# A change to a kernel

A Trainium2 kernel in raw Bass. Each change is traced through the code before it is run; then its result is given, and at the end why.

## The inputs

From the reference program:

~~~python
kernel_name = 'mk_adaln_ffn_d1_seqx_r4_737d5c'
~~~

The reference program's inputs, by name, type and shape:

~~~text
x: float32 [8, 256, 512]
cond_2048: float32 [8, 512]
L0_cond_W_emb: float32 [512, 1024]
L0_cond_b_emb: float32 [1024]
L0_cond_g_norm: float32 [512]
L0_cond_W_qkv: float32 [512, 1536]
L0_cond_g_q: float32 [32]
L0_cond_g_k: float32 [32]
L0_cond_W_out: float32 [512, 512]
L0_ffn_down_w: float32 [512, 256]
L0_ffn_down_b: float32 [256]
L0_ffn_up_w: float32 [256, 512]
L0_ffn_up_b: float32 [512]
L0_ffn_router_w: float32 [512, 8]
L0_ffn_router_b: float32 [8]
L0_ffn_shared_w1: float32 [256, 256]
L0_ffn_shared_b1: float32 [256]
L0_ffn_shared_w2: float32 [256, 256]
L0_ffn_shared_b2: float32 [256]
L0_ffn_core_w: float32 [512, 512]
L0_ffn_core_b: float32 [512]
L0_ffn_e0_w1: float32 [256, 256]
L0_ffn_e0_b1: float32 [256]
L0_ffn_e0_w2: float32 [256, 256]
L0_ffn_e0_b2: float32 [256]
L0_ffn_e1_w1: float32 [256, 512]
L0_ffn_e1_b1: float32 [512]
L0_ffn_e1_w2: float32 [512, 256]
L0_ffn_e1_b2: float32 [256]
L0_ffn_e2_w1: float32 [256, 768]
L0_ffn_e2_b1: float32 [768]
L0_ffn_e2_w2: float32 [768, 256]
L0_ffn_e2_b2: float32 [256]
L0_ffn_e3_w1: float32 [256, 1024]
L0_ffn_e3_b1: float32 [1024]
L0_ffn_e3_w2: float32 [1024, 256]
L0_ffn_e3_b2: float32 [256]
L0_ffn_e4_w1: float32 [256, 256]
L0_ffn_e4_b1: float32 [256]
L0_ffn_e4_w2: float32 [256, 256]
L0_ffn_e4_b2: float32 [256]
L0_ffn_e5_w1: float32 [256, 512]
L0_ffn_e5_b1: float32 [512]
L0_ffn_e5_w2: float32 [512, 256]
L0_ffn_e5_b2: float32 [256]
L0_ffn_e6_w1: float32 [256, 768]
L0_ffn_e6_b1: float32 [768]
L0_ffn_e6_w2: float32 [768, 256]
L0_ffn_e6_b2: float32 [256]
L0_ffn_e7_w1: float32 [256, 1024]
L0_ffn_e7_b1: float32 [1024]
L0_ffn_e7_w2: float32 [1024, 256]
L0_ffn_e7_b2: float32 [256]
~~~

## The kernel

This version passes the check below. Parts that the changes do not touch are left out, as marked.

~~~python
from contextlib import ExitStack
import concourse.bass as bass
from concourse import mybir
ALU = mybir.AluOpType
ACT = mybir.ActivationFunctionType
AX = mybir.AxisListType
F32 = mybir.dt.float32
F32R = mybir.dt.float32r
BF16 = mybir.dt.bfloat16
I32 = mybir.dt.int32
U32 = mybir.dt.uint32
P = 128
HID = [256, 512, 768, 1024, 256, 512, 768, 1024]
HEADS = 16
# ... lines 15 to 17 left out
class Sem:
    def __init__(self, sem):
        self.sem, self.count = sem, 0
    def inc(self, ins, by=1):
        ins.then_inc(self.sem, by)
        self.count += by
        return self.count
def adaln_moe_program(nc, a, out):
    x, cond = a["x"], a["cond"]
    NB, SEQ, D = x.shape
    L = a["down_w"].shape[1]
    E = len(HID)
    NT = NB * SEQ // P
    TB = SEQ // P
    KC = D // P
    LC = L // P
    DH = D // HEADS
    HG = 4
    LAG = 6
    NG = HEADS // HG
# ... lines 38 to 40 left out
    B0 = [sum(NBK[:e]) for e in range(E + 1)]
    NEB = B0[E]
    MAXB = max(NBK)
    ST = 2 * P
    REGION = NB * SEQ + ST
    MAXT = 2 * NB * SEQ // ST + E
    RING = 9
# ... lines 48 to 54 stand in the diff
    slots_dram = nc.dram_tensor("slots_scratch", [E * REGION, L], F32).ap()
    y_dram = nc.dram_tensor("y_scratch", [(MAXT + 1) * ST, L], F32).ap()
    ght_dram = nc.dram_tensor("ght_scratch", [P, NB, LC * SEQ], F32).ap()
    with ExitStack() as top:
        def sbt(name, shape, dt=F32, ctx=top):
            return ctx.enter_context(nc.sbuf_tensor(name, shape, dt))
        def sem(name):
            return top.enter_context(nc.semaphore(name))
        bank = {n: top.enter_context(nc.psum_tensor("ps_" + n, [P, 512], F32))
                for n in ("mm", "t0", "t1", "s0", "s1", "a0", "a1", "pv")}
        b_t, b_s, b_a = (bank["t0"], bank["t1"]), (bank["s0"], bank["s1"]), (bank["a0"], bank["a1"])
        b_mm, b_pv = bank["mm"], bank["pv"]
        resid = sbt("resid", [P, NT, D])
        ident = sbt("ident", [P, P])
        logits = sbt("logits", [P, NT, E])
        onehot = sbt("onehot", [P, 2, NT, E])
        slotf = sbt("slotf", [P, 2, NT])
# ... lines 72 to 74 left out
        slot_idx = sbt("slot_idx", [P, 2, NT], U32)
        gh_tok = sbt("gh_tok", [P, TB, L])
        before = sbt("before", [P, P], BF16)
# ... lines 78 to 83 left out
        v_chosen, e_rank, v_slot, d_slots = sem("v_chosen"), sem("e_rank"), sem("v_slot"), sem("d_slots")
# ... lines 85 to 91 left out
        def place(dve, b, ranks_at):
            def step(ins):
                dve.wait_ge(v_step.sem, v_step.inc(ins))
            dve.wait_ge(e_rank, b + 1)
            step(dve.tensor_tensor(rank[:], ranks_at[:, 0:TB * E].rearrange("p (t e) -> p t e", e=E),
                                   region0[:].unsqueeze(1).to_broadcast([P, TB, E]), ALU.add))
            tiles = slice(b * TB, (b + 1) * TB)
            for k in range(2):
                v_step.inc(dve.tensor_tensor(picked_slot[:, k, :, :], onehot[:, k, tiles, :], rank[:], ALU.mult))
# ... lines 101 to 112 left out
        with ExitStack() as ph:
            def sb(name, shape, dt=F32):
                return sbt(name, shape, dt, ph)
# ... lines 116 to 122 left out
            xs = sb("xs", [P, KC * SEQ])
            xt = pair("xt", [P, KC, SEQ])
            qkraw = sb("qkraw", [P, 4, D])
            sq = sb("sq", [P, 2, D])
            q_tok = sb("q_tok", [P, TB, HEADS, QW], F32R)
            k_tok = sb("k_tok", [P, TB, HEADS, QW], F32R)
            stacks = sb("stacks", [P, 8, 512], F32R)
            att = sb("att", [P, 4, 512])
            v_tok = sb("v_tok", [P, TB, HEADS, VW])
            o_tok = xs[:].rearrange("p (t d) -> p t d", d=D)
            top8 = sb("top8", [P, TB, 8])
# ... lines 134 to 142 stand in the diff
            rs_b = sb("rs_b", [P, 4 * HEADS])
            ssx = sb("ssx", [P, NT])
            rx = sb("rx", [P, NT])
            cond_row = sb("cond_row", [NB, D])
            condT = sb("condT", [P, KC, NB])
            bemb_col = sb("bemb_col", [P, 2 * KC])
            gnorm_col = sb("gnorm_col", [P, KC])
            aff_scale = sb("aff_scale", [P, KC, NB])
            aff_shift = sb("aff_shift", [P, KC, NB])
            gqk = sb("gqk", [P, DH])
            gk_b = sb("gk_b", [P, DH])
            down_bias = sb("down_bias", [P, L])
            router_bias = sb("router_bias", [P, E])
            oT = stacks[:, 0:2, :], stacks[:, 2:4, :]
            yT = stacks[:, 4:6, :], stacks[:, 6:8, :]
            gyT = oT
            o_f, y_f = att[:, 0:2, :], att[:, 2:4, :]
            gy_f = o_f
# ... lines 161 to 172 stand in the diff
            d_ght = sem("d_ght")
            p_const = sem("p_const")
            pc = Sem(p_const)
            v_wsplit, a_wsplit = Sem(sem("v_wsplit")), Sem(sem("a_wsplit"))
            a_ssx = sem("a_ssx")
            e_condT, e_ada = sem("e_condT"), sem("e_ada")
            v_condT, v_ada = sem("v_condT"), sem("v_ada")
            v_xs, e_xT, a_xaff, v_xT = sem("v_xs"), sem("e_xT"), sem("a_xaff"), sem("v_xT")
            e_qkv, a_mm = sem("e_qkv"), sem("a_mm")
# ... lines 182 to 188 stand in the diff
                sem("e_yT"), sem("v_y"), sem("a_yhi"), sem("v_ylo"), sem("a_gy"), sem("a_gyhi"), sem("v_gylo"))
            e_down, v_h, a_gh, e_router, v_logits = sem("e_down"), sem("v_h"), sem("a_gh"), sem("e_router"), sem("v_logits")
            d_yzero = sem("d_yzero")
            e_core, v_core, e_ghT, a_ghT = sem("e_core"), sem("v_core"), sem("e_ghT"), sem("a_ghT")
            parts = []
            wq_dram = a["w_qkv"].rearrange("(c p) n -> p c n", p=P)
            for c in range(KC):
                parts.append((wq_dram[:, c, :], [w[:, c, :] for w in w_qkv], 3 * D))
            for w, name in ((w_out, "w_out"), (w_core, "core_w"), (w_down, "down_w")):
                n = a[name].shape[1]
                dram = a[name].rearrange("(c p) n -> p c n", p=P)
                parts.append((dram, [t[:].rearrange("p c n -> p (c n)") for t in w], KC * n))
            NPART = len(parts)
            def stage_of(n):
                return stage[n % 2 if n < KC else 0]
# ... lines 204 to 210 stand in the diff
                sp.dma_start(resid[:, 0:TB, :], xt_dram[:, 0:TB, :]).then_inc(d_x[0], 16)
                with nc.allow_non_contiguous_dma(reason="columns of biases and gains"):
                    sp.dma_start(bemb_col[:], a["b_emb"].rearrange("(c p) -> p c", p=P)).then_inc(d_small, 16)
                    sp.dma_start(gnorm_col[:], a["g_norm"].rearrange("(c p) -> p c", p=P)).then_inc(d_small, 16)
                    sp.dma_start(w_router[:], a["router_w"].rearrange("(c p) n -> p c n", p=P)).then_inc(d_small, 16)
                    sp.dma_start(gqk[:], a["g_q"].partition_broadcast(P)).then_inc(d_small, 16)
                    sp.dma_start(gk_b[:], a["g_k"].partition_broadcast(P)).then_inc(d_small, 16)
# ... lines 218 to 250 left out
                sp.wait_ge(p_const, P_ZEROS)
                sp.dma_start(y_dram.rearrange("(n p) d -> p n d", p=P),
                             gh_tok[:, 0, :].unsqueeze(1).to_broadcast([P, (MAXT + 1) * ST // P, L])).then_inc(d_yzero, 16)
                for b in range(NB):
                    sp.wait_ge(a_ghT, b + 1)
                    sp.dma_start(ght_dram[:, b, :], ght).then_inc(d_ght, 16)
                sp.wait_ge(d_ght, 16 * NB)
                sp.wait_ge(d_yzero, 16)
            @block.gpsimd
            def _(pool):
                pc.inc(pool.memset(ident[:], 0.0))
# ... lines 262 to 271 stand in the diff
                                 allow_small_or_imprecise_dtypes=True))
                pc.inc(pool.memset(chosen_sum[:, 0, :], 0.0))
# ... lines 274 to 281 stand in the diff
                            pool.wait_ge(v_ss, 4 * b + n - 1)
                        if n == 1 and b >= 2:
                            pool.wait_ge(d_ght, 16 * (b - 1))
                        pool.tensor_tensor(sq[:, n % 2, :], qkraw[:, n, :], qkraw[:, n, :], ALU.mult).then_inc(p_sq, 1)
                        if n % 2 == 0:
                            if n == 0 and b == 0:
                                pool.wait_ge(v_ada, 2)
                            pool.wait_ge(p_sq, 4 * b + n + 1)
                            q = qkraw[:, n, :].rearrange("p (h d) -> p h d", d=DH)
# ... lines 291 to 296 stand in the diff
                def row_squares(b):
                    act.wait_ge(d_x[b], 16)
                    for t in range(TB):
                        i = b * TB + t
                        if i >= 8:
                            act.wait_ge(a_ssx, i - 7)
                        act.activation(stacks[:, i % 8, :], resid[:, i, :], ACT.Square,
                                       accum_out=ssx[:, i:i + 1]).then_inc(a_ssx, 1)
                def split_hi(n):
                    act.wait_ge(d_w[n % 2], 16 * (n // 2 + 1))
                    _, (hi, _), size = parts[n]
                    a_wsplit.inc(act.activation(hi, stage_of(n)[:, 0:size], ACT.Copy))
                def x_affine(b):
                    for c in range(KC):
                        src = (b_t[1], b_a[1])[c // 2][:, (c % 2) * SEQ:(c % 2 + 1) * SEQ]
                        if c % 2 == 0:
                            act.wait_ge(e_xT, 2 * b + c // 2 + 1)
                        if c == 0:
                            act.wait_ge(e_xT, 2 * b + 2)
                        act.activation(xs[:, c * SEQ:(c + 1) * SEQ], src, ACT.Identity,
                                       bias=aff_shift[:, c, b:b + 1], scale=aff_scale[:, c, b:b + 1]).then_inc(a_xaff, 1)
                def copy_chunk(b, n):
                    act.wait_ge(e_qkv, 6 * b + n + 1)
                    if n < 4:
                        act.activation(qkraw[:, n, :], b_mm[:], ACT.Copy).then_inc(a_mm, 1)
                    else:
                        act.activation(v_tok[:, n - 4, :, 0:DH], b_mm[:].rearrange("p (h d) -> p h d", d=DH),
                                       ACT.Copy).then_inc(a_mm, 1)
# ... lines 325 to 334 stand in the diff
                row_squares(0)
                for n in range(W_QKV_PARTS):
                    split_hi(n)
                row_squares(1)
                act.wait_ge(v_ada, 1)
                x_affine(0)
                act.wait_ge(v_wsplit.sem, W_QKV_PARTS)
# ... lines 342 to 349 left out
                act.wait_ge(p_const, P_VONES)
                copy_chunk(0, 4)
                copy_chunk(0, 5)
                q_hi(0, range(4))
                row_squares(4)
                row_squares(5)
                split_hi(W_CORE_PARTS)
                row_squares(6)
                row_squares(7)
                x_affine(1)
                act.wait_ge(v_wsplit.sem, NPART)
                for b in range(NB):
                    for s in range(HEADS + LAG):
                        if s < HEADS and s % 2 == 0:
                            ev_T(b, s)
                        if s < HEADS and s % HG == HG - 1 and b + 1 < NB:
                            copy_chunk(b + 1, s // HG)
                        if s >= LAG:
                            exp(b, s - LAG)
                    for i in range(2):
                        act.wait_ge(e_oT, 2 * b + i + 1)
                        act.activation(o_f[:, i, :], b_t[i][:], ACT.Copy).then_inc(a_of, 1)
# ... lines 372 to 374 left out
                    for i in range(2):
                        act.wait_ge(v_y, 2 * b + i + 1)
                        act.activation(yT[0][:, i, :], y_f[:, i, :], ACT.Copy).then_inc(a_yhi, 1)
                    for i in range(2):
                        act.activation(gy_f[:, i, :], y_f[:, i, :], ACT.Gelu).then_inc(a_gy, 1)
                    for i in range(2):
                        act.wait_ge(a_gy, 2 * b + i + 1)
                        act.activation(gyT[0][:, i, :], gy_f[:, i, :], ACT.Copy).then_inc(a_gyhi, 1)
                    if b + 1 < NB:
                        q_hi(b + 1, (2, 3))
                        copy_chunk(b + 1, 5)
                    for t in range(TB):
                        act.wait_ge(v_h, 2 * b + t + 1)
                        act.activation(gh_tok[:, t, :], gh_tok[:, t, :], ACT.Gelu).then_inc(a_gh, 1)
                    if b + 2 < NB:
                        x_affine(b + 2)
                    act.wait_ge(e_ghT, b + 1)
                    if b >= 1:
                        act.wait_ge(d_ght, 16 * b)
                    act.activation(ght, b_t[0][:], ACT.Copy).then_inc(a_ghT, 1)
            @block.vector
            def _(dve):
                def step(ins):
                    dve.wait_ge(v_step.sem, v_step.inc(ins))
                def rsqrt(dst, tmp, src, mean_over):
                    step(dve.tensor_scalar(src, src, 1.0 / mean_over, EPS, ALU.mult, ALU.add))
                    step(dve.tensor_single_scalar(tmp.bitcast(I32), src.bitcast(I32), 1, ALU.logical_shift_right))
                    step(dve.tensor_scalar(dst.bitcast(I32), tmp.bitcast(I32), -1, 0x5F3759DF, ALU.mult, ALU.add))
                    for _ in range(3):
                        step(dve.tensor_tensor(tmp, dst, dst, ALU.mult))
                        step(dve.scalar_tensor_tensor(out=tmp, in0=tmp, scalar=-0.5, in1=src, op0=ALU.mult, op1=ALU.mult))
                        step(dve.scalar_tensor_tensor(out=dst, in0=tmp, scalar=1.5, in1=dst, op0=ALU.add, op1=ALU.mult))
                def split_lo(n):
                    dve.wait_ge(a_wsplit.sem, n + 1)
                    _, (hi, lo), size = parts[n]
                    v_wsplit.inc(dve.tensor_tensor(lo, stage_of(n)[:, 0:size], hi.bitcast(F32), ALU.subtract))
                def scale_x(b):
                    for t in range(TB):
                        i = b * TB + t
                        dve.tensor_scalar(xs[:, t * D:(t + 1) * D], resid[:, i, :], rx[:, i:i + 1], None,
                                          ALU.mult).then_inc(v_xs, 1)
                def split_x(b):
# ... lines 417 to 420 left out
                    dve.tensor_tensor(lo, xs[:], hi.bitcast(F32), ALU.subtract).then_inc(v_xT, 1)
                def sum_squares(b, n):
                    dve.wait_ge(p_sq, 4 * b + n + 1)
                    dve.tensor_reduce(ss[:, n, :], sq[:, n % 2, :].rearrange("p (h d) -> p h d", d=DH),
                                      AX.X, ALU.add).then_inc(v_ss, 1)
                def head_norms(b):
                    dve.wait_ge(v_ss, 4 * (b + 1))
                    flat = lambda t: t[:].rearrange("p n h -> p (n h)")
                    rsqrt(flat(rs), rs_b[:], flat(ss), DH)
                    dve.wait_ge(p_gq, 2 * (b + 1))
                def normalise(b, ns):
                    for n in ns:
                        q = qkraw[:, n, :].rearrange("p (h d) -> p h d", d=DH)
                        dve.tensor_tensor(q, q, rs[:, n, :].unsqueeze(2).to_broadcast([P, HEADS, DH]),
                                          ALU.mult).then_inc(v_qn, 1)
# ... lines 436 to 442 stand in the diff
                    for t in range(TB):
                        ins = dve.max(top8[:, t, :], logits[:, b * TB + t, :])
                        v_step.inc(ins)
                    dve.wait_ge(v_step.sem, v_step.count)
                    for t in range(TB):
                        v_step.inc(dve.max_index(idx8[:, t, :], top8[:, t, :], logits[:, b * TB + t, :]))
# ... lines 449 to 452 left out
                    for k in range(2):
                        v_step.inc(dve.tensor_tensor(onehot[:, k, tiles, :], iota_e[:, 0:E].unsqueeze(1).to_broadcast([P, TB, E]),
                                                     idxf[:, :, k:k + 1].to_broadcast([P, TB, E]), ALU.is_equal))
                    dve.wait_ge(v_step.sem, v_step.count)
                    step(dve.tensor_tensor(chosen[:], onehot[:, 0, tiles, :], onehot[:, 1, tiles, :], ALU.add))
                    for t in range(TB):
                        ins = dve.tensor_tensor(chosen_sum[:, t + 1, :], chosen_sum[:, t, :], chosen[:, t, :], ALU.add)
# ... lines 460 to 462 left out
                def norm(b, g):
                    dve.wait_ge(e_PV, NG * b + g + 1)
                    pv = b_pv[:, 0:TB * HG * VW].rearrange("p (t j w) -> p t j w", t=TB, w=VW)
                    dve.reciprocal(rden[:], pv[:, :, :, DH]).then_inc(v_rden, 1)
                    dve.wait_ge(v_rden, NG * b + g + 1)
                    for t in range(TB):
                        o = o_tok[:, t, g * HG * DH:(g + 1) * HG * DH].rearrange("p (j d) -> p j d", d=DH)
                        dve.tensor_tensor(o, pv[:, t, :, 0:DH], rden[:, t, :].unsqueeze(2).to_broadcast([P, HG, DH]),
                                          ALU.mult).then_inc(v_norm, 1)
                def row_max(b, h):
                    dve.wait_ge(e_S, HEADS * b + h + 1)
                    dve.tensor_reduce(rowmax[:, (h // HG) % 2, :, h % HG], b_s[h % 2][:].rearrange("p (t k) -> p t k", t=TB),
                                      AX.X, ALU.max).then_inc(v_max, 1)
                dve.wait_ge(e_condT, 1)
                dve.tensor_copy(condT[:], b_s[0][:, 0:KC * NB].rearrange("p (c b) -> p c b", b=NB)).then_inc(v_condT, 1)
                dve.wait_ge(a_ssx, TB)
# ... lines 479 to 488 left out
                step(dve.tensor_tensor(aff_shift[:], ada[:, KC:, :], bemb_col[:, KC:].unsqueeze(2).to_broadcast([P, KC, NB]), ALU.add))
                step(dve.tensor_tensor(aff_scale[:], ada[:, 0:KC, :], bemb_col[:, 0:KC].unsqueeze(2).to_broadcast([P, KC, NB]), ALU.add))
                gn = gnorm_col[:].unsqueeze(2).to_broadcast([P, KC, NB])
                dve.scalar_tensor_tensor(out=aff_scale[:], in0=aff_scale[:], scalar=1.0, in1=gn,
                                         op0=ALU.add, op1=ALU.mult).then_inc(v_ada, 1)
                dve.scalar_tensor_tensor(out=gqk[:], in0=gqk[:], scalar=float(DH) ** -0.5, in1=gk_b[:],
                                         op0=ALU.mult, op1=ALU.mult).then_inc(v_ada, 1)
                for e, hid in enumerate(HID):
                    step(dve.tensor_scalar(router_bias[:, e:e + 1], router_bias[:, e:e + 1],
# ... lines 498 to 504 stand in the diff
                dve.wait_ge(a_ssx, 2 * TB)
                rsqrt(rx[:, TB:2 * TB], rs_b[:, 0:TB], ssx[:, TB:2 * TB], D)
                scale_x(1)
                sum_squares(0, 0)
                split_lo(W_QKV_PARTS)
                sum_squares(0, 1)
# ... lines 511 to 514 left out
                normalise(0, range(4))
                q_lo(0, range(4))
                split_lo(W_CORE_PARTS)
                split_x(1)
                dve.wait_ge(a_ssx, NT)
                rsqrt(rx[:, 2 * TB:NT], rs_b[:, 0:NT - 2 * TB], ssx[:, 2 * TB:NT], D)
                for b in range(NB):
# ... lines 522 to 528 stand in the diff
                            choose(b - 1)
                        if b >= 1 and s == HG:
                            place(dve, b - 1, b_pv)
# ... lines 532 to 539 stand in the diff
                            norm(b, (s - LAG) // HG - 1)
                    for i in range(2):
                        dve.wait_ge(a_of, 2 * b + i + 1)
                        dve.tensor_copy(oT[0][:, i, :], o_f[:, i, :]).then_inc(v_oT, 1)
                        dve.wait_ge(v_oT, 4 * b + 2 * i + 1)
                        dve.tensor_tensor(oT[1][:, i, :], o_f[:, i, :], oT[0][:, i, :].bitcast(F32), ALU.subtract).then_inc(v_oT, 1)
                    if b + 2 < NB:
# ... lines 547 to 553 left out
                    for i in range(2):
                        dve.wait_ge(a_yhi, 2 * b + i + 1)
                        dve.tensor_tensor(yT[1][:, i, :], y_f[:, i, :], yT[0][:, i, :].bitcast(F32), ALU.subtract).then_inc(v_ylo, 1)
                    if b + 1 < NB:
                        q_lo(b + 1, (0, 1))
                    for i in range(2):
                        dve.wait_ge(a_gyhi, 2 * b + i + 1)
                        dve.tensor_tensor(gyT[1][:, i, :], gy_f[:, i, :], gyT[0][:, i, :].bitcast(F32), ALU.subtract).then_inc(v_gylo, 1)
                    for t in range(TB):
# ... lines 563 to 567 left out
                        dve.tensor_tensor(gh_tok[:, t, :], b_a[0][:, t * L:(t + 1) * L], down_bias[:], ALU.add).then_inc(v_h, 1)
# ... lines 569 to 571 left out
                    dve.tensor_tensor(logits[:, b * TB:(b + 1) * TB, :], b_pv[:, 0:TB * E].rearrange("p (t e) -> p t e", e=E),
                                      router_bias[:].unsqueeze(1).to_broadcast([P, TB, E]), ALU.add).then_inc(v_logits, 1)
                    if b + 2 < NB:
                        split_x(b + 2)
                    for t in range(TB):
                        dve.wait_ge(e_core, TB * b + t + 1)
# ... lines 578 to 580 left out
            def _(pe):
# ... lines 582 to 585 left out
                def x_T(b):
# ... lines 587 to 589 left out
                    for half in range(2):
                        if half == 1 and b >= 2:
                            pe.wait_ge(a_exp, HEADS * (b - 1))
                        for c in (2 * half, 2 * half + 1):
                            for t in range(TB):
                                mm = pe.transpose((b_t[1], b_a[1])[half][:, (c % 2) * SEQ + t * P:(c % 2) * SEQ + (t + 1) * P],
                                                  xs[:, t * D + c * P:t * D + (c + 1) * P], ident[:])
                        mm.then_inc(e_xT, 1)
                CHUNKS = [(0, 0), (0, 1), (1, 0), (1, 1), (0, 2), (1, 2)]
                def qkv(b, n, c):
                    t, part = CHUNKS[n]
# ... lines 601 to 607 left out
                    mm = three(b_mm[:], [w[:, c, t * P:(t + 1) * P] for w in xt],
                               [w[:, c, part * D:(part + 1) * D] for w in w_qkv], c == 0, c == KC - 1)
                    if c == KC - 1:
                        mm.then_inc(e_qkv, 1)
                def stack_T(b, h):
                    if h == 0:
                        pe.wait_ge(v_qlo, 4 * (b + 1))
                        if b >= 1:
                            pe.wait_ge(a_ghT, b)
                    if h == 1:
                        pe.wait_ge(a_xaff, KC * min(b + 2, NB))
                    if h >= 2:
                        if h % 2 == 0:
                            pe.wait_ge(a_evT, 8 * b + h // 2)
# ... lines 622 to 633 stand in the diff
                        pe.wait_ge(a_evT, 8 * b + h // 2 + 1)
                    else:
                        pe.wait_ge(v_evT, 8 * b + h // 2 + 1)
                    if h >= 2:
# ... lines 638 to 644 stand in the diff
                    mm.then_inc(e_S, 1)
                def max_T(b, g):
                    pe.wait_ge(v_max, HEADS * b + HG * (g + 1))
                    pe.wait_ge(v_evT, 8 * b + min(2 * g + 3, HEADS // 2))
                    for t in range(TB):
                        mm = pe.transpose(b_t[1][0:HG, t * P:(t + 1) * P], rowmax[:, g % 2, t, :], ident[:])
# ... lines 651 to 669 stand in the diff
                    pe.wait_ge(a_exp, HEADS * b + h + 1)
                    if j == 0:
                        if g >= 1:
                            pe.wait_ge(v_norm, 2 * (NG * b + g))
                        else:
                            pe.wait_ge(a_mm, 6 * b + 6)
                            if b >= 1:
                                pe.wait_ge(v_slot, b)
                    for t in range(TB):
                        for k in range(TB):
                            o = (t * HG + j) * VW
                            mm = pe.matmul(b_pv[:, o:o + VW], att[:, h % 4, k * SEQ + t * P:k * SEQ + (t + 1) * P],
                                           v_tok[:, k, h, :], start=k == 0, stop=k == TB - 1)
                    if j == HG - 1:
                        mm.then_inc(e_PV, 1)
# ... lines 685 to 691 stand in the diff
                                mm = pe.transpose(b_t[half][:, (c % 2) * SEQ + t * P:(c % 2) * SEQ + (t + 1) * P],
                                                  o_tok[:, t, c * P:(c + 1) * P], ident[:])
                        mm.then_inc(e_oT, 1)
                def feat(w, c):
                    return w[:, c // 2, (c % 2) * SEQ:(c % 2 + 1) * SEQ]
                def y_T(b):
                    pe.wait_ge(v_oT, 4 * (b + 1))
                    if b == 0:
                        pe.wait_ge(v_wsplit.sem, W_OUT_PARTS)
                    for f in range(KC):
                        for c in range(KC):
                            mm = three(b_s[f // 2][:, (f % 2) * SEQ:(f % 2 + 1) * SEQ],
# ... lines 704 to 707 left out
                def down_and_router(b):
# ... lines 709 to 712 left out
                    pe.wait_ge(a_exp, HEADS * (b + 1))
                    for t in range(TB):
                        for c in range(KC):
                            mm = three(b_a[0][:, t * L:(t + 1) * L], [feat(w, c)[:, t * P:(t + 1) * P] for w in yT],
# ... lines 717 to 723 left out
                def core(b):
                    pe.wait_ge(a_gyhi, 2 * (b + 1))
                    pe.wait_ge(v_gylo, 2 * (b + 1))
                    for t in range(TB):
# ... lines 728 to 730 left out
                        mm.then_inc(e_core, 1)
                def gh_T(b):
                    pe.wait_ge(a_gh, TB * (b + 1))
                    for c in range(LC):
                        for t in range(TB):
                            mm = pe.transpose(b_t[0][:, c * SEQ + t * P:c * SEQ + (t + 1) * P], gh_tok[:, t, c * P:(c + 1) * P], ident[:])
                    mm.then_inc(e_ghT, 1)
                pe.wait_ge(d_small, 16 * SMALL)
                pe.wait_ge(p_const, P_IDENT)
                for c in range(KC):
                    mm = pe.transpose(b_s[0][:, c * NB:(c + 1) * NB], cond_row[:, c * P:(c + 1) * P], ident[0:NB, 0:NB])
# ... lines 742 to 754 left out
                for b in range(NB):
                    for s in range(HEADS + LAG + 1):
                        if s < HEADS:
                            stack_T(b, s)
                            if b + 1 < NB:
                                qkv(b + 1, s // HG, s % HG)
                        if LAG <= s < HEADS + LAG:
                            scores_T(b, s - LAG)
                        if 1 <= s <= HEADS:
# ... lines 764 to 768 left out
                        if s > HG and s % HG == 1 and s // HG <= NG:
                            max_T(b, s // HG - 1)
# ... lines 771 to 783 left out
        with ExitStack() as ph:
            def sb(name, shape, dt=F32):
                return sbt(name, shape, dt, ph)
# ... lines 787 to 791 left out
            acc = sb("acc", [P, NT, L])
# ... lines 793 to 795 left out
            ghT_f = sb("ghT_f", [P, 2, QB * LC * SEQ])
            ghT = pair("ghT", [P, 2, QB * LC * SEQ])
# ... lines 798 to 812 left out
            y_rows = sb("y_rows", [P, 2, NT])
            y_idx = sb("y_idx", [P, 2, NT], U32)
            picked = sb("picked2", [P, 2, NT, E])
            ex = sb("ex", [P, NT, E])
            gate = sb("gate", [P, 2, NT])
            zz = sb("zz", [P, 4, NT])
            gx = sb("gx", [P, NT, KX])
# ... lines 820 to 824 left out
            gxT = wst[0][0:KX].rearrange("p k w n -> p (k w n)")[:, 0:NT * P]
            upst = wst[0][:, NBK[0]].rearrange("p w n -> p (w n)")
            assert LC * D == 2 * LC * BLK and NT * P <= NBK[2] * 2 * LC * BLK
# ... lines 828 to 878 left out
            def _(sp):
# ... lines 880 to 898 left out
                sp.dma_start(corr_rhs[2 * E:KX, :], a["s_b2"].unsqueeze(0)).then_inc(d_misc, 16)
# ... lines 900 to 903 left out
                sp.wait_ge(d_slots, 16 * 2 * NT)
# ... lines 905 to 922 left out
                for i in range(NT):
                    sp.wait_ge(v_up, i + 1)
                    sp.dma_start(out_dram[:, i, :], resid[:, i, :]).then_inc(d_out, 16)
                sp.wait_ge(d_out, 16 * NT)
            @block.gpsimd
            def _(pool):
                pk.inc(pool.memset(y_slots[:], 0.0))
                pk.inc(pool.memset(gx[:, :, E:2 * E], 1.0))
                pk.inc(pool.memset(gx[:, :, 2 * E:KX], SHARED_SCALE))
                def split_lo(n, src, slot):
                    for w, hi_ready in ((0, a_whi), (1, v_whi)):
                        pool.wait_ge(hi_ready, n + 1)
                        pool.tensor_tensor(ring[1][:, slot, w, :], src[:, w, :], ring[0][:, slot, w, :].bitcast(F32),
                                           ALU.subtract).then_inc(p_wlo, 1)
# ... lines 937 to 947 left out
                for e in range(2, E):
# ... lines 949 to 952 left out
                    if e == 4:
                        pool.wait_ge(d_misc, 16 * MISC)
                        pk.inc(pool.tensor_tensor(bias_out[:, 0, :], bias_out[:, 0, :], bias_out[:, 1, :], ALU.add))
                    if e >= 4:
                        pool.wait_ge(pk.sem, P_CONST + 1)
                        for i in range((e - 4) * NT // 4, (e - 3) * NT // 4):
                            pk.inc(pool.tensor_tensor(resid[:, i, :], resid[:, i, :], bias_out[:, 0, :], ALU.add))
                pool.wait_ge(v_idx, 1)
                pool.wait_ge(a_stored, 1)
                for i in range(NT):
# ... lines 963 to 970 left out
            def _(act):
                def split_w1(n, src, slot):
                    act.activation(ring[0][:, slot, 0, :], src[:, 0, :], ACT.Copy).then_inc(a_whi, 1)
# ... lines 974 to 983 left out
                for u in range(NB + 1):
# ... lines 985 to 994 left out
                    if u == 2:
                        act.wait_ge(d_misc, 16 * MISC)
                        act.activation(w_up[0][:], upst, ACT.Copy).then_inc(a_uhi, 1)
                    if u >= 1:
                        for tt in range(2):
                            act.wait_ge(e_y, (u - 1) * 2 + tt + 1)
                            act.activation(acc[:, (u - 1) * 2 + tt, :], y_bank[(u - 1) % 2][tt][:, 0:L], ACT.Copy,
# ... lines 1002 to 1005 left out
                act.activation(xT[0][:], x_bank[:], ACT.Copy).then_inc(a_xhi, 1)
                for e in range(E):
# ... lines 1008 to 1011 left out
                    with act.Fori(first[e], first[e + 1]) as T:
# ... lines 1013 to 1018 left out
                        act.activation(xT[0][:], x_bank[:], ACT.Copy).then_inc(a_xhi, 1)
                        act.wait_ge(d_y, T * 16 + 16)
                        for tt in range(2):
                            act.wait_ge(e_y, T * 2 + (Y0 + tt + 1))
                            act.activation(y_slots[:, tt, :], y_bank[0][tt][:, 0:L], ACT.Copy).then_inc(a_y, 1)
# ... lines 1024 to 1030 left out
                act.activation(stored[:], ident[0:1, 0:1], ACT.Copy).then_inc(a_stored, 1)
                image_rows(act, 1, image_row, first[E])
                for i in range(NT):
# ... lines 1034 to 1036 left out
                    act.activation(accT[0][:, i % 2, :], bank[("t0", "t1")[i % 2]][:, 0:LC * P], ACT.Copy).then_inc(a_ahi, 1)
            @block.vector
            def _(dve):
                def step(ins):
                    dve.wait_ge(vk.sem, vk.inc(ins))
                def split_gh(q):
# ... lines 1043 to 1047 left out
                    dve.tensor_tensor(ghT[1][:, q % 2, :], ghT_f[:, q % 2, :], ghT[0][:, q % 2, :].bitcast(F32),
                                      ALU.subtract).then_inc(v_glo, 1)
# ... lines 1050 to 1053 left out
                def split_hid(k, hb, done, by):
# ... lines 1055 to 1057 left out
                    dve.tensor_tensor(hid[1][:, k % 2, hb, :], hid_f[:, k % 2, hb, :], hid[0][:, k % 2, hb, :].bitcast(F32),
                                      ALU.subtract).then_inc(v_hlo, by)
# ... lines 1060 to 1062 left out
                for w, hi_ready in ((0, a_whi), (1, v_whi)):
                    dve.wait_ge(hi_ready, 1)
                    dve.tensor_tensor(ring[1][:, SHARED_SLOT, w, :], wst[1][:, MAXB - 1, w, :],
                                      ring[0][:, SHARED_SLOT, w, :].bitcast(F32), ALU.subtract).then_inc(v_slo, 1)
                split_gh(0)
                split_gh(1)
                def tiles():
# ... lines 1070 to 1075 left out
                    step(dve.tensor_scalar(first_f[:, 0:1], counts[:, 0:1], 0.0, None, ALU.mult))
# ... lines 1077 to 1081 left out
                    step(dve.tensor_scalar(row_f[:, 2, :], first_f[:, 0:E], 1.0, float(ST), ALU.add, ALU.mult))
                    step(dve.tensor_tensor(row_f[:, 1, :], row_f[:, 2, :], counts[:], ALU.add))
                    dve.tensor_copy(route_i[:, 1:3, 0:E], row_f[:, 0:2, :]).then_inc(v_rows, 1)
                def logits_down():
                    step(dve.tensor_reduce(zz[:, 0, :], logits[:], AX.X, ALU.max))
                    dve.tensor_tensor(ex[:], logits[:], zz[:, 0, :].unsqueeze(2).to_broadcast([P, NT, E]),
                                      ALU.subtract).then_inc(v_gate, 1)
                def route():
                    step(dve.tensor_tensor(row_f[:, 2, :], row_f[:, 2, :], region0[:], ALU.subtract))
                    for k in range(2):
                        step(dve.tensor_tensor(picked[:, k], onehot[:, k], row_f[:, 2, :].unsqueeze(1).to_broadcast([P, NT, E]), ALU.mult))
# ... lines 1093 to 1095 left out
                def probabilities():
# ... lines 1097 to 1100 left out
                    step(dve.tensor_tensor(picked[:, 1], onehot[:, 1], ex[:], ALU.mult))
                    step(dve.tensor_reduce(zz[:, 2, :], picked[:, 1], AX.X, ALU.add))
                    step(dve.tensor_tensor(zz[:, 2, :], zz[:, 2, :], zz[:, 1, :], ALU.mult))
                    dve.tensor_tensor(zz[:, 2, :], zz[:, 2, :], zz[:, 1, :], ALU.subtract).then_inc(v_gate, 1)
                def gates():
# ... lines 1106 to 1108 left out
                    step(dve.tensor_tensor(gate[:, 1, :], gate[:, 0, :], zz[:, 2, :], ALU.mult))
                    for k in range(2):
                        step(dve.tensor_tensor(picked[:, k], onehot[:, k], gate[:, k, :].unsqueeze(2).to_broadcast([P, NT, E]), ALU.mult))
                    step(dve.tensor_tensor(picked[:, 0], picked[:, 0], picked[:, 1], ALU.add))
                    dve.wait_ge(pk.sem, P_CONST)
                    dve.tensor_scalar(gx[:, :, 0:E], picked[:, 0], -1.0, 1.0, ALU.mult, ALU.add).then_inc(v_gates, 1)
                first = []
                for u in range(NB):
# ... lines 1117 to 1131 left out
                    if u == 2:
                        dve.wait_ge(a_uhi, 1)
                        dve.tensor_tensor(w_up[1][:], upst, w_up[0][:].bitcast(F32), ALU.subtract).then_inc(v_ulo, 1)
                dve.wait_ge(a_xhi, 1)
                dve.tensor_tensor(xT[1][:], x_bank[:], xT[0][:].bitcast(F32), ALU.subtract).then_inc(v_xlo, 1)
                for e in range(E):
# ... lines 1138 to 1141 left out
                    with dve.Fori(first[e], first[e + 1]) as T:
# ... lines 1143 to 1146 left out
                        dve.tensor_tensor(xT[1][:], x_bank[:], xT[0][:].bitcast(F32), ALU.subtract).then_inc(v_xlo, 1)
# ... lines 1148 to 1150 left out
                for q in range(NT // 4):
                    dve.wait_ge(e_gxT, q + 1)
                    dve.tensor_copy(gxT[:, q * 4 * P:(q + 1) * 4 * P], h_bank[q // 2][q % 2][0:KX, :]).then_inc(v_gxT, 1)
                for i in range(NT + 2):
                    if i < NT:
                        dve.wait_ge(d_got[i % YR], 32 * (i // YR + 1))
                        for k in range(2):
                            step(dve.scalar_tensor_tensor(out=acc[:, i, :], in0=y_got[:, i % YR, k, :], scalar=gate[:, k, i:i + 1],
                                                          in1=acc[:, i, :], op0=ALU.mult, op1=ALU.add))
                        dve.wait_ge(e_corr, i + 1)
                        dve.tensor_tensor(acc[:, i, :], acc[:, i, :], h_bank[0][i % 2][:, 0:L], ALU.add).then_inc(v_sum, 1)
                    if 1 <= i <= NT:
                        w = i - 1
                        dve.wait_ge(a_ahi, w + 1)
                        dve.tensor_tensor(accT[1][:, w % 2, :], bank[("t0", "t1")[w % 2]][:, 0:LC * P], accT[0][:, w % 2, :].bitcast(F32),
                                          ALU.subtract).then_inc(v_alo, 1)
                    if i >= 2:
                        w = i - 2
                        dve.wait_ge(e_up, w + 1)
                        if w == 0:
                            dve.wait_ge(pk.sem, P_RESID + NT)
                        dve.tensor_tensor(resid[:, w, :], resid[:, w, :], y_bank[0][w % 2][:], ALU.add).then_inc(v_up, 1)
            @block.tensor
            def _(pe):
# ... lines 1175 to 1191 left out
                def shared_hidden(u):
# ... lines 1193 to 1198 left out
                    for hb in range(HB):
                        hidden(h_bank[u % 2][hb], SHARED_SLOT, hb,
                               lambda c: [w[:, q % 2, (u % QB) * LC * SEQ + c * SEQ:(u % QB) * LC * SEQ + (c + 1) * SEQ]
                                          for w in ghT]).then_inc(e_h, 1)
                def x_T(ready):
                    pe.wait_ge(d_xs, ready)
                    for c in range(LC):
                        for t in range(2):
                            mm = pe.transpose(x_bank[:, c * ST + t * P:c * ST + (t + 1) * P], x_slots[:, t, c * P:(c + 1) * P], ident[:])
# ... lines 1208 to 1248 left out
                for q in range(NT // 4):
                    for t in range(4):
                        mm = pe.transpose(h_bank[q // 2][q % 2][0:KX, t * P:(t + 1) * P], gx[:, 4 * q + t, :], ident[:])
# ... lines 1252 to 1256 left out
                pe.wait_ge(v_gxT, NT // 4)
                for part in d_m:
                    pe.wait_ge(part, 8 * E)
                corr(0)
                corr(1)
                for i in range(NT + 1):
                    if i < NT:
# ... lines 1264 to 1266 left out
                        for c in range(LC):
                            mm = pe.transpose(bank[("t0", "t1")[i % 2]][:, c * P:(c + 1) * P], acc[:, i, c * P:(c + 1) * P], ident[:])
                        mm.then_inc(e_aT, 1)
                        if i + 2 < NT:
# ... lines 1271 to 1312 left out
~~~

## The check

Each version is built for the chip and then run in the instruction-level simulator with its race detector on. The run must end, and the outputs must be finite and agree with the reference within bounds. A version can fail by a data race, a semaphore race, a deadlock, NaN or inf, wrong values, a read of memory that it has not written, or a refusal by the build. The simulator fills memory that was never written with NaN and refuses most reads of bytes that still belong to an earlier tile. The race detector takes semaphore waits and drains, with what follows from them, as order. Queue order serves between TensorE's matmuls and transposes, except in the row-tile case below; on another engine it does not order a compute instruction's write after an earlier compute instruction's read, whatever the distance. It also counts as data races, when nothing orders them, two engines on one PSUM bank and 32-partition quadrant, reads included; two matmuls from different row tiles of one tiling mode into one bank and quadrant; and two Pool instructions in which different Q7 cores both read or both write the same 16 partitions, the cores being counted from each operand's start partition. A wait on an engine's compute instruction covers its earlier compute instructions. Most reads of SBUF or PSUM bytes last written under another tensor's name are refused, padding included.

## Change 1, to the kernel above

~~~diff
--- before.py
+++ after.py
@@ -48,7 +48,7 @@
     CH = 512
     NCH = NB * SEQ // CH
     VW = DH + 1
-    QW = 4 * DH
+    QW = 3 * DH
     assert SEQ == 256 and D == 512 and L == 256 and DH == 32 and TB == 2
     xt_dram = x.rearrange("b (t p) d -> p (b t) d", p=P)
     out_dram = out.rearrange("b (t p) d -> p (b t) d", p=P)
@@ -134,9 +134,7 @@
             idx8 = sb("idx8", [P, TB, 8], U32)
             idxf = sb("idxf", [P, TB, 8])
             ght = sq[:, 1, :]
-            negmax_row = sb("negmax_row", [P, 2, SEQ], F32R)
             rowmax = sb("rowmax", [P, 2, TB, HG])
-            sel = sb("sel", [P, HG, P], F32R)
             rden = sb("rden", [P, TB, HG])
             ss = sb("ss", [P, 4, HEADS])
             rs = sb("rs", [P, 4, HEADS])
@@ -161,12 +159,12 @@
             stage = att[:].rearrange("p a b -> p (a b)"), qkraw[:].rearrange("p a b -> p (a b)")
             emb_stage = sq[:].rearrange("p a b -> p (a b)"), v_tok[:].rearrange("p t h w -> p (t h w)")[:, 0:2 * D]
             def quarter(n, part):
-                w = (q_tok, k_tok)[n % 2][:, n // 2, :, :]
+                w = (q_tok, k_tok)[n % 2][:, n // 2, :, :].rearrange("p h (r d) -> p h r d", d=DH)
                 if n % 2 == 0:
-                    return w.rearrange("p h (r l d) -> p h r l d", l=2, d=DH)[:, :, :, part, :]
-                return w.rearrange("p h (l r d) -> p h l r d", l=2, d=DH)[:, :, part, :, :]
-            def twice(n):
-                return qkraw[:, n, :].rearrange("p (h d) -> p h d", d=DH).unsqueeze(2).to_broadcast([P, HEADS, 2, DH])
+                    return w[:, :, 1:2, :] if part else w[:, :, 0:3:2, :]
+                return w[:, :, 2:3, :] if part else w[:, :, 0:2, :]
+            def times(n, r):
+                return qkraw[:, n, :].rearrange("p (h d) -> p h d", d=DH).unsqueeze(2).to_broadcast([P, HEADS, r, DH])
             d_x = [sem(f"d_x{b}") for b in range(NB)]
             d_small, d_wemb = sem("d_small"), [sem("d_wemb0"), sem("d_wemb1")]
             d_w = [sem("d_w0"), sem("d_w1")]
@@ -182,7 +180,7 @@
             p_sq, p_gq, v_ss = sem("p_sq"), sem("p_gq"), sem("v_ss")
             v_qn, a_qhi, v_qlo = sem("v_qn"), sem("a_qhi"), sem("v_qlo")
             e_T, a_evT, v_evT = sem("e_T"), sem("a_evT"), sem("v_evT")
-            e_S, v_max, e_mT, v_mrow = sem("e_S"), sem("v_max"), sem("e_mT"), sem("v_mrow")
+            e_S, v_max, e_mT, v_mrow, p_sel = sem("e_S"), sem("v_max"), sem("e_mT"), sem("v_mrow"), sem("p_sel")
             e_ST, a_exp, e_PV, v_rden, v_norm = sem("e_ST"), sem("a_exp"), sem("e_PV"), sem("v_rden"), sem("v_norm")
             e_oT, a_of, v_oT = sem("e_oT"), sem("a_of"), sem("v_oT")
             e_yT, v_y, a_yhi, v_ylo, a_gy, a_gyhi, v_gylo = (
@@ -204,7 +202,7 @@
             W_QKV_PARTS, W_OUT_PARTS, W_CORE_PARTS, W_DOWN_PARTS = KC, KC + 1, KC + 2, KC + 3
             block = ph.enter_context(nc.Block())
             SMALL = 8
-            P_IDENT, P_ZEROS, P_CONSTS, P_VONES = 2, 4, 8, 9
+            P_IDENT, P_ZEROS, P_CONSTS, P_VONES = 2, 3, 7, 8
             @block.sync
             def _(sp):
                 sp.dma_start(cond_row[:], cond).then_inc(d_small, 16)
@@ -262,10 +260,9 @@
                 pool.wait_ge(p_const, 1)
                 pc.inc(pool.affine_select(out=ident[:], in_=ident[:], compare_op=ALU.not_equal, fill=1.0,
                                           base=0, pattern=[[-1, P]], channel_multiplier=1))
-                pc.inc(pool.memset(negmax_row[:].bitcast(F32), 0.0))
                 pc.inc(pool.memset(gh_tok[:], 0.0))
                 pc.inc(pool.memset(ones[:], 1.0))
-                pool.wait_ge(p_const, 5)
+                pool.wait_ge(p_const, 4)
                 pc.inc(pool.affine_select(out=before[:], in_=ones[:], compare_op=ALU.is_gt, fill=0.0,
                                           base=0, pattern=[[1, P]], channel_multiplier=-1))
                 pc.inc(pool.iota(iota_e[:], pattern=[[1, E + 1]], base=0, channel_multiplier=0,
@@ -274,8 +271,19 @@
                 assert pc.count == P_CONSTS
                 pool.wait_ge(e_ada, KC)
                 pc.inc(pool.memset(v_tok[:, :, :, DH:VW], 1.0))
+                def select_heads(b):
+                    if b == 0:
+                        pool.wait_ge(a_ssx, NT)
+                    else:
+                        pool.wait_ge(e_core, TB * b)
+                    one = ident[QW:QW + HG, QW:QW + HG].unsqueeze(1).unsqueeze(3).to_broadcast([HG, 2, HG, SEQ])
+                    pool.tensor_copy(stacks[QW:QW + HG, :, SEQ:2 * SEQ].rearrange("p (r j) n -> p r j n", j=HG),
+                                     one).then_inc(p_sel, 1)
+                    pool.wait_ge(p_sel, b + 1)
                 g_b = gqk[:].unsqueeze(1).to_broadcast([P, HEADS, DH])
                 for b in range(NB):
+                    if b >= 1:
+                        select_heads(b - 1)
                     for n in range(4):
                         pool.wait_ge(a_mm, 6 * b + n + 1)
                         if 4 * b + n >= 2:
@@ -291,6 +299,7 @@
                             pool.tensor_tensor(q, q, g_b, ALU.mult).then_inc(p_gq, 1)
                         if n == 1 and b >= 2:
                             scatter(pool, b - 2)
+                select_heads(NB - 1)
                 scatter(pool, NB - 2)
             @block.scalar
             def _(act):
@@ -325,10 +334,10 @@
                 def q_hi(b, ns):
                     for n in ns:
                         act.wait_ge(v_qn, 4 * b + n + 1)
-                        act.activation(quarter(n, 0), twice(n), ACT.Copy).then_inc(a_qhi, 1)
+                        act.activation(quarter(n, 0), times(n, 2), ACT.Copy).then_inc(a_qhi, 1)
                 def ev_T(b, h):
                     act.wait_ge(e_T, HEADS * b + h + 1)
-                    act.activation(stacks[:, h % 8, :], b_t[h % 2][:], ACT.Copy).then_inc(a_evT, 1)
+                    act.activation(stacks[0:QW, h % 8, :], b_t[h % 2][0:QW, :], ACT.Copy).then_inc(a_evT, 1)
                 def exp(b, h):
                     act.wait_ge(e_ST, HEADS * b + h + 1)
                     act.activation(att[:, h % 4, :], b_a[h % 2][:], ACT.Exp).then_inc(a_exp, 1)
@@ -436,7 +445,7 @@
                 def q_lo(b, ns):
                     for n in ns:
                         dve.wait_ge(a_qhi, 4 * b + n + 1)
-                        dve.tensor_tensor(quarter(n, 1), twice(n), quarter(n, 0).bitcast(F32), ALU.subtract).then_inc(v_qlo, 1)
+                        dve.tensor_tensor(quarter(n, 1), times(n, 1), quarter(n, 0)[:, :, 0:1, :].bitcast(F32), ALU.subtract).then_inc(v_qlo, 1)
                 def choose(b):
                     tiles = slice(b * TB, (b + 1) * TB)
                     dve.wait_ge(v_logits, b + 1)
@@ -498,7 +507,6 @@
                                            -COST_LAMBDA * 2 * L * hid, None, ALU.add))
                 dve.wait_ge(p_const, P_CONSTS)
                 step(dve.tensor_scalar(region0[:], iota_e[:, 0:E], float(REGION), None, ALU.mult))
-                step(dve.tensor_copy(sel[:], ident[:, 0:HG].unsqueeze(2).to_broadcast([P, HG, P])))
                 split_lo(2)
                 split_lo(3)
                 split_x(0)
@@ -522,7 +530,7 @@
                     for s in range(HEADS + LAG + 1):
                         if s < HEADS and s % 2 == 1:
                             dve.wait_ge(e_T, HEADS * b + s + 1)
-                            dve.tensor_copy(stacks[:, s % 8, :], b_t[1][:]).then_inc(v_evT, 1)
+                            dve.tensor_copy(stacks[0:QW, s % 8, :], b_t[1][0:QW, :]).then_inc(v_evT, 1)
                         if 1 <= s <= HEADS:
                             row_max(b, s - 1)
                         if b >= 1 and s == 1:
@@ -532,8 +540,10 @@
                         if s > HG and s % HG == 1 and s // HG <= NG:
                             g = s // HG - 1
                             dve.wait_ge(e_mT, NG * b + g + 1)
-                            dve.tensor_scalar(negmax_row[0:HG, g % 2, :], b_t[1][0:HG, 0:SEQ], -1.0, None,
-                                              ALU.mult).then_inc(v_mrow, 1)
+                            for i in range(g % 2 * HG, (g % 2 + 1) * HG, 2):
+                                dve.tensor_scalar(stacks[QW:QW + HG, i:i + 2, 0:SEQ],
+                                                  b_t[1][0:HG, 0:SEQ].unsqueeze(1).to_broadcast([HG, 2, SEQ]),
+                                                  -1.0, None, ALU.mult).then_inc(v_mrow, 1)
                         if s >= HG and s % HG == 0 and s <= HEADS and b + 1 < NB:
                             sum_squares(b + 1, s // HG - 1)
                         if s >= LAG + HG and (s - LAG) % HG == 0:
@@ -622,12 +632,12 @@
                         else:
                             pe.wait_ge(v_evT, 8 * b + h // 2)
                     if h >= 7 and h % HG == HG - 1:
-                        pe.wait_ge(v_mrow, NG * b + h // HG)
+                        pe.wait_ge(v_mrow, 2 * (NG * b + h // HG))
                     for half, src in ((0, q_tok), (1, k_tok)):
                         for t in range(TB):
                             w = src[:, t, h, :].bitcast(F32)
                             o = (half * TB + t) * P
-                            mm = pe.transpose(b_t[h % 2][:, o:o + P], w, ident[:])
+                            mm = pe.transpose(b_t[h % 2][0:QW, o:o + P], w, ident[:])
                     mm.then_inc(e_T, 1)
                 def scores(b, h):
                     if h % 2 == 0:
@@ -638,7 +648,7 @@
                         pe.wait_ge(v_max, HEADS * b + h - 1)
                     elif b >= 1:
                         pe.wait_ge(v_core, TB * b)
-                    st = stacks[:, h % 8, :]
+                    st = stacks[0:QW, h % 8, :]
                     for t in range(TB):
                         mm = pe.matmul(b_s[h % 2][:, t * SEQ:(t + 1) * SEQ], st[:, t * P:(t + 1) * P], st[:, SEQ:2 * SEQ],
                                        start=True, stop=True)
@@ -651,19 +661,20 @@
                     mm.then_inc(e_mT, 1)
                 def scores_T(b, h):
                     g, j = h // HG, h % HG
-                    if j == 0:
-                        pe.wait_ge(v_mrow, NG * b + g + 1)
+                    if h == 0:
+                        pe.wait_ge(p_sel, b + 1)
+                    if j % 2 == 0:
+                        pe.wait_ge(v_mrow, 2 * (NG * b + g) + j // 2 + 1)
                     if h >= 2:
                         pe.wait_ge(a_exp, HEADS * b + h - 1)
                     else:
                         if b >= 1:
                             pe.wait_ge(v_h, TB * b)
                         pe.wait_ge(a_xaff, KC * min(b + 2, NB))
-                    st = stacks[:, h % 8, :]
+                    st = stacks[0:QW + HG, h % 8, :]
                     for k in range(TB):
-                        o = b_a[h % 2][:, k * SEQ:(k + 1) * SEQ]
-                        pe.matmul(o, st[:, SEQ + k * P:SEQ + (k + 1) * P], st[:, 0:SEQ], start=True, stop=False)
-                        mm = pe.matmul(o, sel[:, j, :], negmax_row[:, g % 2, :], start=False, stop=True)
+                        mm = pe.matmul(b_a[h % 2][:, k * SEQ:(k + 1) * SEQ], st[:, SEQ + k * P:SEQ + (k + 1) * P], st[:, 0:SEQ],
+                                       start=True, stop=True)
                     mm.then_inc(e_ST, 1)
                 def values(b, h):
                     g, j = h // HG, h % HG
@@ -685,7 +696,7 @@
                 def o_T(b):
                     pe.wait_ge(v_norm, 2 * NG * (b + 1))
                     pe.wait_ge(a_evT, 8 * (b + 1))
-                    pe.wait_ge(v_mrow, NG * (b + 1))
+                    pe.wait_ge(v_mrow, 2 * NG * (b + 1))
                     for half in range(2):
                         for c in (2 * half, 2 * half + 1):
                             for t in range(TB):
~~~

### Trace

1. Hunks in order.
- QW goes 128 to 96: q_tok, k_tok shrink.
- negmax_row and sel are dropped.
- `quarter` and `times` view three 32-wide parts per head.
- Semaphore p_sel is added.
- P_ZEROS, P_CONSTS, P_VONES become 3, 7, 8; the negmax memset goes; a literal 5 becomes 4.
- `select_heads` on Pool writes stacks rows 96:100, columns 256:512, all 8 slots. It is called at the head of trips b >= 1 and after the loop.
- q_hi, q_lo, ev_T and the DVE evacuation use the new widths; the sel copy goes.
- DVE writes minus the maxima into stacks rows 96:100, columns 0:256, in two instructions per group.
- stack_T, scores, scores_T and o_T take new rows and doubled v_mrow counts.

2. Constant counts. memset ident 1, affine_select 2, gh_tok 3, ones 4, before 5, iota 6, chosen_sum 7, v_tok 8. The gh_tok reader waits for P_ZEROS = 3, the affine_select on ones waits for 4, and the assert sees 7. All agree.

3. Split algebra. For q, n = 0: hi goes to parts 0 and 2 (`0:3:2`), lo to part 1. For k, n = 1: hi goes to parts 0 and 1 (`0:2`), lo to part 2. The dot product over 96 rows is hi·hi + lo·hi + hi·lo. Only lo·lo is lost, a product of two rounding residues, far below the leading term. Shapes: hi is [128,16,2,32] on both sides. For lo, `times(n, 1)` and `quarter(n, 0)[:, :, 0:1, :]` are both [128,16,1,32]. With NumPy-like indexing, 0:3:2 has two elements. The three parts cover all 96 columns, so the transpose reads nothing unwritten.

4. Transposes and evacuation. Input [128,96] gives output rows 0:96 of b_t. Both evacuations copy rows 0:96, and scores reads st[0:96]. K of 96 or 100 starts at row 0 and exceeds 64, so both lie in the full-height row position with output on 128 partitions.

5. The folded product. scores_T of head h, j = h % 4, contracts 100 rows. Rows 96:100 of the stationary side hold ident[96+p, 96+j] in slot 4r+j, thus 1 only for p = j. The moving side rows hold -max of head 4g+p. The sum adds -max of head 4g+j to every key row, as the removed second matmul did. h % 8 = 4(g % 2) + j, so the slot matches. One matmul with start=True, stop=True is a complete group.

6. Operand legality of the new writes. Pool: ident[96:100, 96:100] becomes [4,1,4,1], broadcast to [4,2,4,256]; the output view is p, r (step 2048), j (512), n (1), so three free dims. Both are SBUF, start 96. DVE: one PSUM input at partition 0, [4,2,256] with a zero step, and an SBUF output at 96; a single tensor input, so the two-SBUF-input hazard does not arise. The start at 96 can only make an instruction be held, where the previous Vector output into SBUF started in another quadrant.

7. Are rows 96:100 written before scores_T(0,0)? At s = 6 PE waits `p_sel, b + 1` = 1 and v_mrow >= 1. The first mrow instruction writes slots 0 and 1, enough for j = 0 and 1. At j = 2 the wait is for 2. Group 1 (h = 4): 2·1+0+1 = 3, slots 4 and 5. Batch 1, g = 3, j = 2: 2·7+1+1 = 16, the last increment of that batch. Correct.

8. Do row_squares destroy selectors? They write whole slots i % 8 up to i = 15. select_heads(0) waits `a_ssx, NT`, so it follows all of them. ACT's later ev_T writes stop at row 96. At batch end oT, yT and gyT cover all partitions and wipe the selectors, hence the rewrite per batch.

9. Is select_heads(b), b >= 1, ordered after users of the wiped stacks? It waits e_core >= 2b, all of core(b-1). core waited for a_gyhi and v_gylo 2b; DVE's v_ylo work and oT work lie earlier on its queue, and PE's y_T and scores_T are earlier too. The lines that call down_and_router and core are left out. DVE consumes down's result (v_h) before it waits for e_core, which fits down first, but the call order is not printed. Later: oT writes need e_oT, and o_T comes after scores_T(b,0), which took p_sel. Closed apart from the unseen order.

10. Do mrow writes overtake readers? Group g writes after e_mT for g, issued at PE step 4g+5. By then scores_T has reached head 4g-1. The previous reader group of those slots ends at 4g-5. For g = 2: head 7 issued, heads 0 to 3 are the ones being replaced. For g = 0 of a later batch, max_T follows the previous batch on PE, and its transposes follow that batch's work. Ordered by `dve.wait_ge(e_mT, ...)`.

11. Bank b_t[1]. max_T(g) writes it; mrow reads it twice. The next PE writer is stack_T h = 4g+7, waiting 2(NG·b + h//4): h = 7 gives 2, both reads of g = 0; h = 15 in batch 0 gives 6. The last group is covered by o_T with 2·4·(b+1) = 8. Each total includes the second read.

12. Pool core mapping. select_heads starts at partition 96, so its Q7 numbering differs from instructions starting at 0, and the Trainium skill's GPSIMD Engine Reference says consecutive Pool instructions are no barrier between cores. Which earlier ones could be open? For b = 0, a_ssx 16 comes after q_hi(0), which needs v_qn, which needs v_ss 4 and p_gq 2, so p_sq 4 is finished. For b >= 1, DVE's sum_squares(b,3) at s = 16 of batch b-1 precedes v_gylo and so core(b-1); trip b's last multiply is finished, and its earlier ones with it. Afterwards `pool.wait_ge(p_sel, b + 1)` stops the next instruction. The ident affine_select is covered by p_const >= 4. Ordered on both sides.

13. Does Pool stall anyone? For batch b, Pool must finish trip b: a_mm 6b+4 arrives at s = 15 of batch b-1, scatter(b-2) needs place(b-2) at s = 4 of batch b-1, and e_core 2b ends batch b-1. None depends on p_sel b+1. Trip b+1 needs a_mm from s = 3 of batch b, which PE reaches before its p_sel wait or after it, with select_heads(b) already free. For b = 0, ACT reaches row_squares(7) needing only Pool trip 0. The final select_heads(NB-1) stands before scatter(NB-2), so place(NB-2) at s = 4 is not demanded first. No cycle.

14. Weighing. No fault is found. The riskiest access is Pool's `stacks[QW:QW + HG, :, SEQ:2 * SEQ]` write amid shared use of stacks; it is closed by the waits on a_ssx NT and e_core TB·b before it, and by p_sel in scores_T after it. The unprinted PE call order and the partition-96 operands leave some doubt. The forecast is a pass.

Verdict before the run: it passes the check (chance of passing: 85 in 100).

### Result

The version failed with a data race.

~~~text
RaceCondition: Serialization hazard (Pool instruction with Q7 core 6 reading SBUF partitions 96-111 then Pool instruction with Q7 core 0 reading SBUF partitions 96-111): the earlier instruction completes at semaphore $104 >= 64 and engine Pool has only waited for $104 >= 0 when the current instruction issues; two Q7 cores both reading, or both writing, the same 16 SBUF partitions at the same time can corrupt data and hang the Pool engine (seen on trn2 hardware). Make the Pool engine wait for the earlier instruction's completion before it issues the current one.
Earlier instruction:
I-179 :  PL DMACopy out=[dt.float32@slots_scratch_set:[[256, 18432], [1, 256]]] in=[dt.float32@gh_tok_set+256:[[512, 128], [1, 256]], dt.uint32@slot_idx_set+17:[[32, 128], [1, 1]], R[Pool_val_18431_177]] queue=qPoolDynamic mode=Copy oob_is_err=True cce_op=AluOpType.bypass single_packet=False ant_dge_precooked=False  update:S[d_slots]+=16
Current instruction:
I-189 :  PL TensorCopy wait:S[e_core]>=4 out=[dt.float32r@stacks_set+393472:[[4096, 4], [512, 8], [1, 256]]] in=[dt.float32@ident_set+12384:[[128, 4], [0, 2], [1, 4], [0, 256]]]  update:S[p_sel]++1
~~~

## Trying a fix

Step 12 checked Pool's multiplies but missed its scatter DMAs. I-179 increments `d_slots`, so $104 is that semaphore. Its `slot_idx_set+17` is k = 1, tile 1 (16 + 1): the fourth DMA of `scatter(pool, 0)`, hence count 64. It reads `gh_tok` from partition 0, so core 6 serves 96-111. I-189 waits `e_core` >= 4 = TB * 2: it is `select_heads(2)`, whose new `pool.tensor_copy` reads `ident` from partition 96, as core 0. Trip 2 issues the scatter before trip 3 calls the copy, and `e_core` does not imply its completion. Before `select_heads(b)`, Pool has issued scatters 0 to b - 2, each adding 64. Every call with b >= 2, the final one included, needs 64 * (b - 1). A wait inside the function serves them all; `p_sel` already protects later instructions.

~~~diff
--- before.py
+++ after.py
@@ -277,4 +277,6 @@
                     else:
                         pool.wait_ge(e_core, TB * b)
+                    if b >= 2:
+                        pool.wait_ge(d_slots, 16 * 2 * TB * (b - 1))
                     one = ident[QW:QW + HG, QW:QW + HG].unsqueeze(1).unsqueeze(3).to_broadcast([HG, 2, HG, SEQ])
                     pool.tensor_copy(stacks[QW:QW + HG, :, SEQ:2 * SEQ].rearrange("p (r j) n -> p r j n", j=HG),
~~~

For b = 2 the new count is 64, exactly what the message asks; each later call adds one scatter, and the last call asks 64 * (NB - 2). All counted DMAs are already issued, so no wait can depend on a later Pool instruction, and further increments come only after it. The total agrees with `16 * 2 * NT`. The remaining risk is a fault beyond batch 2 or in the left-out order of PE calls, which seems small. Chance of passing: 88 in 100.

The patched version passed the check.

The run confirms that the new `d_slots` wait closes the reported pair and that the build, race detector and values pass. The patched version was not run on a chip. The patch cures the fault: each count covers just the scatters already issued. It gives up the overlap of the selector copy with scatters in flight. The count of 64 per scatter call rests on left-out lines, but agrees with `16 * 2 * NT`. One sentence of the try claims too much: the message does not say that `gh_tok` is what core 6 reads. `slot_idx` starts at partition 0 as well, and by the Trainium skill's page "DMA: Bandwidth & Descriptors" the DMA engines move a copy's data while Q7 cores make its descriptors. The wait on `d_slots` covers both reads.

## Why change 1 failed

The deciding rule comes from the message and the stated check: two Pool instructions in which different Q7 cores both read, or both write, the same 16 partitions need an order through completion, and Pool's queue does not give it.

The scatters stood in the passing kernel too. What protected them is that the printed Pool compute instructions in that loop start at partition 0, so their cores are numbered alike.

The message says the hazard can corrupt data and hang the Pool engine on trn2, so a run on a chip could give wrong results or hang. That was not run here.

The trace in hindsight. Step 12 went wrong. It saw that `select_heads` starts at partition 96 and asked "Which earlier ones could be open?", but answered only for the multiplies and the ident affine_select. It left out `scatter(pool, b - 2)`, which issues Pool instructions too, and then concluded "Ordered on both sides". Step 14 carried the error on with "No fault is found": it weighed the instruction's write into `stacks`, while the message names its read of `ident`, which the waits on `a_ssx` and `e_core` do not order after the scatters.

In the failing version the only printed wait on `d_slots` is `sp.wait_ge(d_slots, 16 * 2 * NT)`, in the second phase and on the sync engine. Waits on `p_sq` cover compute instructions, while a DMA's data and index reads are known to be finished by its own semaphore.

Step 13 named the scatters, but only as a possible stall. It also noted that the last selector copy precedes `scatter(NB-2)`, without asking about the scatter of batch NB - 3 before it, which may still be open in the same way; the patched version waits for it as well. The counts in steps 2, 7 and 11 recount correctly, the 8 that step 11 gives for `o_T` being that of batch 0.

To carry over. When a Pool instruction is added, compare its operands' start partitions with those of every earlier Pool instruction, DMAs included, that may still be open. Where different Q7 cores would both read or both write the same 16 partitions, find a chain of waits, ending on Pool, or an explicit Pool drain, that orders the earlier one's completion before the new instruction. Do the same for the Pool instructions that follow it.
